# Selective state-space scan, diagonal S5 scan and two top-2 expert mixtures

A Trainium2 kernel in raw Bass, and a series of changes to it. Each change is traced through the code, then its result is given.

The kernel handles eight sequences of 512 steps by 128 channels, one turn of 128 slots each. In every slot an engine first issues its `pair`, the part of the selective scan that belongs to that slot, and `weave` then issues the tasks whose yielded slot has come: `pre_a` prepares the next sequence, while `post` runs layer norms 1 to 4, the two expert mixtures and the diagonal scan of the preceding one. `act` writes the decays into the two-deep PSUM ring `da`, `v` scans them, and `act` refills a ring position only after the `scanned` count allows it. The matrix products listed in `PE_STEPS` pass through three PSUM banks, `H`, `G` and `Y`: `claim` on `pe` waits for the `drained` count of the bank, `got` on the readers waits for its `filled` count, and `before` derives both from the sorted `PE_STEPS`. All other hand-overs are explicit semaphores that count sequences, halves or instructions.

## The inputs

The reference program's inputs, by name, type and shape:

~~~text
L0_attn_a_x: float32 [8, 512, 128]
L0_attn_a_Wi: float32 [128, 512]
L0_attn_a_bi: float32 [512]
L0_attn_a_Wx: float32 [256, 384]
L0_attn_a_bx: float32 [384]
L0_attn_a_Wdt: float32 [64, 256]
L0_attn_a_bdt: float32 [256]
L0_attn_a_A_log: float32 [256, 64]
L0_attn_a_Dp: float32 [256]
L0_attn_a_Wo: float32 [256, 128]
L0_attn_a_bo: float32 [128]
L0_attn_a_gamma: float32 [128]
L0_attn_a_beta: float32 [128]
L0_attn_b_Lambda_re: float32 [64]
L0_attn_b_Lambda_im: float32 [64]
L0_attn_b_B: float32 [64, 128, 2]
L0_attn_b_C: float32 [128, 64, 2]
L0_attn_b_D: float32 [128]
L0_attn_b_log_step: float32 [64, 1]
L0_ffn_Wg: float32 [128, 8]
L0_ffn_W1: float32 [8, 128, 256]
L0_ffn_W2: float32 [8, 128, 256]
L0_ffn_W3: float32 [8, 256, 128]
~~~

## The kernel

This version passes the check below. Parts that the changes do not touch are left out, as marked.

~~~python
from contextlib import ExitStack
import concourse.bass as bass
from concourse import mybir
ALU = mybir.AluOpType
ACT = mybir.ActivationFunctionType
F32 = mybir.dt.float32
BF16 = mybir.dt.bfloat16
I32 = mybir.dt.int32
AX_X = mybir.AxisListType.X
NB, L, D = 8, 512, 128
DI, NS = 256, 64
E, HID = 8, 256
TT = L // 128
PAIRS = DI // 2
HALF = PAIRS // 2
QUADS, PER_QUAD = 4, 16
EPS = 1e-5
LOWEST = -1e30
DUOS, DUO_HALF = PAIRS // 2, PAIRS // 4
D_RING, W_RING, H_RING = 2, 3, 4
CHUNKS, PER_CHUNK = 4, 4
SUM_AT = 6
Y_LAG = 4
ADD_LAG = 1
PI = 3.141592653589793
MOE_AT = {1: 26, 2: 92}
QUARTER_SLOTS = {1: 7, 2: 7}
def tile_at(m, j):
    return QUARTER_SLOTS[m] * j // 4
def output_at(m, e):
    return tile_at(m, 2 * e + 1) + 1 + Y_LAG
S5_AT = MOE_AT[1] + output_at(1, E - 1) + ADD_LAG + 1
GATES_AT, RES_AT = 24, 36
MATRICES_AT = 46
PRE_AT = 61
LN_AT = [PRE_AT - 8, 7, 17, S5_AT, MOE_AT[2] - 10]
RSTD_LAG, NORM_LAG = 4, 6
ROUTE = 14
EARLY_LOADS, LATE_LOADS = 20, 15
GAP_TILE = 2
PE_STEPS = [
    (5, "post", "Y", "z"), (MOE_AT[1] - 1, "post", "Y", "x1T"), (MOE_AT[1], "post", "Y", "lg1"),
    (S5_AT + 8, "post", "Y", "uT"), (S5_AT + 10, "post", "H", "P1"), (S5_AT + 10, "post", "Y", "P2"),
    (S5_AT + 17, "post", "H", "s5"), (S5_AT + 20, "post", "Y", "s5t"),
    (MOE_AT[2] - 2, "post", "Y", "x3T"), (MOE_AT[2], "post", "Y", "lg2"),
] + [(PRE_AT + _n, "pre", _b, _name) for _n, _b, _name in (
    (0, "H", "xnT"), (2, "G", "in0"), (3, "H", "in1"), (5, "G", "in2"), (6, "H", "in3"), (10, "G", "draw"),
    (11, "H", "Bp"), (12, "G", "C0"), (13, "H", "C1"), (16, "G", "dt0"), (17, "H", "dt1"))]
for _m, _s in MOE_AT.items():
    PE_STEPS += [(_s + tile_at(_m, _j), "post", "H", f"h{_m}_{_j}") for _j in range(2 * E)]
    PE_STEPS += [(_s + tile_at(_m, _j) + 1, "post", "G", f"g{_m}_{_j}") for _j in range(2 * E)]
    PE_STEPS += [(_s + output_at(_m, _e), "post", "Y", f"y{_m}_{_e}") for _e in range(E)]
PE_STEPS.sort(key=lambda s: (s[0], s[1] != "post"))
SLOT = {name: slot for slot, _, _, name in PE_STEPS}
BANK = {name: bank for _, _, bank, name in PE_STEPS}
def tile_of(k):
    return k // HALF, (k % HALF) // QUADS, k % QUADS
def before_in_ring(duo, ring):
    return duo - ring if duo >= ring else max(d for d in range(DUOS) if d % ring == duo % ring) - DUOS
def moe_pe(m):
    return sorted([(MOE_AT[m], "lg", 0)] + [(MOE_AT[m] + tile_at(m, j), "h", j) for j in range(2 * E)]
                  + [(MOE_AT[m] + tile_at(m, j) + 1, "g", j) for j in range(2 * E)]
                  + [(MOE_AT[m] + output_at(m, e), "y", e) for e in range(E)], key=lambda s: s[0])
def moe_v(m):
    return sorted([(MOE_AT[m] + tile_at(m, j) + 1, "h", j) for j in range(2 * E)]
                  + [(MOE_AT[m] + tile_at(m, j) + 2, "g", j) for j in range(2 * E)]
                  + [(MOE_AT[m] + output_at(m, e) + 1 + ADD_LAG, "y", e) for e in range(E)], key=lambda s: s[0])
class Turn:
    def __init__(self, b, pre, post, pres, posts):
        self.b, self.pre, self.post, self.pres, self.posts = b, pre, post, pres, posts
    def before(self, name):
        bank = BANK[name]
        steps = [s for s in PE_STEPS if s[2] == bank]
        per = {kind: sum(s[1] == kind for s in steps) for kind in ("pre", "post")}
        here = [s[3] for s in steps if (s[1] == "pre" and self.pre) or (s[1] == "post" and self.post)]
        return 1 + self.pres * per["pre"] + self.posts * per["post"] + here.index(name)
def both(one, other):
    left = [[next(g), g] for g in (one, other)]
    while left:
        first = min(left, key=lambda n: n[0])
        yield first[0]
        first[0] = next(first[1], None)
        left = [n for n in left if n[0] is not None]
def known(n, below):
    return isinstance(n, int) and n < below
def weave(pair, tasks):
    todo = [[t, next(t, None)] for t in tasks]
    for slot in range(PAIRS if pair else 0):
        pair(slot)
        for t in todo:
            while t[1] is not None and t[1] <= slot:
                t[1] = next(t[0], None)
    while any(t[1] is not None for t in todo):
        t = min((t for t in todo if t[1] is not None), key=lambda t: t[1])
        t[1] = next(t[0], None)
def hybrid_kernel(nc, x, Wi, bi, Wx, bx, Wdt, bdt, A_log, Dp, Wo, bo, gamma, beta, Lre, Lim, SB, SC, SD, log_step,
                  Wg, W1, W2, W3, c_ident, c_sel, c_wsum, c_rev, u_rows, out):
    d_rows = nc.dram_tensor("d_rows", (NB, DI, L), F32, kind="Internal").ap()
    b_rows = nc.dram_tensor("b_rows", (NB, NS, L), F32, kind="Internal").ap()
    with ExitStack() as ctx:
        def sb(name, shape, dt=F32):
            return ctx.enter_context(nc.sbuf_tensor(name, shape, dt))
        def sem(name):
            return ctx.enter_context(nc.semaphore(name))
        wi = sb("wi", [128, 2 * DI]); wx = sb("wx", [128, 2, 2 * NS + DI])
        wdt = sb("wdt", [NS, DI]); wo = sb("wo", [128, 2, D]); wg = sb("wg", [128, E])
        w1 = sb("w1", [128, E, HID]); w2 = sb("w2", [128, E, HID]); w3 = sb("w3", [128, E, 2, D])
        ident = sb("ident", [128, 128])
        wsum = sb("wsum", [128, 32])
        rev = sb("rev", [128, E])
        hbi = sb("hbi", [128, 4]); bxd = sb("bxd", [NS, 1]); bxb = sb("bxb", [NS, 1]); bxc = sb("bxc", [128, 2])
        bdts = sb("bdts", [128, 2]); dps_ = sb("dps_", [128, 2]); bcs = sb("bcs", [128, 3, D])
        one_col = sb("one_col", [128, 1]); mhalf = sb("mhalf", [128, TT]); minus = sb("minus", [128, TT])
        al = sb("al", [128, 2 * QUADS, PER_QUAD]); nega = al
        s5p = sb("s5p", [128, 3]); s5w = sb("s5w", [128, 32]); s5i = sb("s5i", [128, 1], I32)
        mb = sb("mb", [128, 2, 128]); mc = sb("mc", [128, 2, 128])
        cosT = sb("cosT", [128, L]); sinT = sb("sinT", [128, L]); rT = sb("rT", [128, L]); sdt = sb("sdt", [128, 1])
        xnew = sb("xnew", [128, TT, D]); xn = sb("xn", [128, TT, D]); xnT = sb("xnT", [128, L])
        th = sb("th", [128, 2, L]); vh = sb("vh", [128, 2, L]); spa, du, dl = th, th, vh
        xs = sb("xs", [128, 2, L]); sres = sb("sres", [128, 2, L])
        draw = sb("draw", [NS, L]); btmp = sb("btmp", [NS, L]); cm = sb("cm", [128, 2, L])
        dr = sb("dr", [128, 2, QUADS, L]); ur = sb("ur", [128, 2, QUADS, L]); br = sb("br", [128, PER_QUAD, L])
        cg = sb("cg", [128, 2, L]); xd = sb("xd", [128, 2, L]); resa = sb("resa", [128, TT, D])
        w = sb("w", [128, W_RING, 2, L]); h = sb("h", [128, H_RING, 2, L])
        y3 = sb("y3", [128, 2, L])
        z = sb("z", [128, TT, D]); x1 = sb("x1", [128, TT, D]); nrm = sb("nrm", [128, TT, D]); nT = sb("nT", [128, L])
        bst = sb("bst", [128, 5, TT, 6]); bag = sb("bag", [128, 5, TT, 2]); var = sb("var", [128, 5, TT]); rs = sb("rs", [128, 5, TT]); nm = sb("nm", [128, 5, TT])
        lg = sb("lg", [128, TT, E]); rt = sb("rt", [128, 6, TT, E]); rc = sb("rc", [128, 4, TT])
        tq = sb("tq", [128, 2, L]); sq = sb("sq", [128, 2, L]); aq = sb("aq", [128, 4, L])
        rows, ones1 = aq[0:1, 0, 0:3 * D].rearrange("a (n c) -> a n c", n=3), aq[0:1, 1, 0:128]
        sbt, sct = z[0:NS, 0:2, :].rearrange("p a c -> p (a c)").rearrange("p (h j) -> p h j", j=2), z[:, 2, :].rearrange("p (n j) -> p n j", j=2)
        bb, cc = nrm[0:NS, :, :], x1[:, 0:2, :].rearrange("p j (c n) -> p j c n", c=2)
        zt = [tq[:, 0, :], tq[:, 1, :], sq[:, 0, :], sq[:, 1, :]]
        yT = zt[2]
        banks = {n: ctx.enter_context(nc.psum_tensor("bank" + n, [128, 512], F32)) for n in "HGY"}
        da = [ctx.enter_context(nc.psum_tensor(f"da{j}", [128, 2, 512], F32)) for j in range(D_RING)]
        ys = ctx.enter_context(nc.psum_tensor("ys", [128, 512], F32))
# ... lines 138 to 159 left out
        def turns(eng, pre_a, scan, post):
            weave(None, [pre_a(Turn(-1, True, False, 0, 0))])
            scan(Turn(0, True, False, 1, 0))
            with eng.Fori(1, NB - 1) as b:
                scan(Turn(b, True, True, b + 1, b - 1))
            scan(Turn(NB - 1, False, True, NB, NB - 2))
            weave(None, [post(Turn(NB, False, True, NB, NB - 1))])
        def tasks_of(t, pre_a, post, extra=()):
            return ([post(t)] if t.post else []) + ([pre_a(t)] if t.pre else []) + list(extra)
        @block.sync
        def _(sp):
            loaded = []
            def load(dst, src):
                loaded.append(sp.dma_start(dst, src).then_inc(loads if len(loaded) < EARLY_LOADS else late_loads, 16))
            def load_columns(dst, src, at, n):
                for m in range(n):
                    load(dst[:, m:m + 1], src[at + 128 * m:at + 128 * (m + 1)].rearrange("(p a) -> p a", a=1))
# ... lines 177 to 204 left out
            def store_b(t):
                i = t.b + 1
                sp.wait_ge(drained[BANK["Bp"]], t.before("Bp") + 1)
                sp.nop(nofuse=True)
                sp.dma_start(b_rows[i], btmp[:, :]).then_inc(b_stored, 16)
            def store_steps(t, half):
                i = t.b + 1
                for n, rows_ in enumerate((d_rows, u_rows)):
                    if n == 0:
                        sp.wait_ge(drained[BANK[f"dt{half}"]], t.before(f"dt{half}") + 1)
                    else:
                        sp.wait_ge(inputs_ready, 2 * i + half + 1)
                    sp.nop(nofuse=True)
                    sp.dma_start(rows_[i, 128 * half:128 * half + 128, :].rearrange("(i q) t -> q i t", q=QUADS), (dl, du)[n][:, half, :]).then_inc(steps_stored[half], 16)
# ... lines 219 to 229 left out
            def load_b(i, chunk):
                sp.wait_ge(b_stored, 16 * i + 16)
                sp.nop(nofuse=True)
                if not known(i, 1):
                    sp.wait_ge(product_ready, DUOS * (i - 1) + DUO_HALF + 2 * PER_CHUNK * (chunk + 1))
                    sp.nop(nofuse=True)
                src = b_rows[i].rearrange("(j n) t -> j (n t)", j=QUADS)[:, PER_CHUNK * chunk * L:PER_CHUNK * (chunk + 1) * L]
                sp.dma_start(br[:, PER_CHUNK * chunk:PER_CHUNK * (chunk + 1), :].rearrange("p n t -> p (n t)"),
                             src.unsqueeze(0).to_broadcast([32, QUADS, PER_CHUNK * L])).then_inc(b_in[chunk], 16)
            def pre_a(t):
                i = t.b + 1
                first = known(t.b, 0)
                if not first:
                    yield PRE_AT - 14
                    sp.wait_ge(normed[0], 4 * i)
                    sp.nop(nofuse=True)
                    sp.dma_start(xnew[:, :, :], x[i].rearrange("(a p) c -> p a c", p=128)).then_inc(x_in, 16)
                yield SLOT["Bp"] + 4
                store_b(t)
                yield HALF + 18
                for chunk in range(CHUNKS if first else 1):
                    load_b(i, chunk)
                yield SLOT["dt1"] + 10
                store_steps(t, 0)
                yield SLOT["dt1"] + 12
                load_steps(i, 0)
                yield SLOT["dt1"] + 14
                store_steps(t, 1)
                if first:
                    load_steps(i, 1)
                else:
                    for chunk in (1, 2):
                        yield HALF + 18 + 16 * chunk
                        load_b(i, chunk)
            def post(t):
                c = t.b - 1
                yield 0
                if not known(c, 1):
                    sp.wait_ge(x_out, 16 * c)
                    sp.nop(nofuse=True)
                sp.dma_start(x1[:, :, :], x[c].rearrange("(a p) c -> p a c", p=128)).then_inc(residual_in, 16)
                yield PAIRS - 1
                sp.wait_ge(sequence_done, c + 1)
                sp.nop(nofuse=True)
                sp.dma_start(out[c].rearrange("(a p) c -> p a c", p=128), x1[:, :, :]).then_inc(x_out, 16)
            def scan(t):
                def pair(k):
                    if k == 0 and not known(t.b, 1):
                        load_b(t.b, CHUNKS - 1)
                        load_steps(t.b, 1)
                weave(pair, tasks_of(t, pre_a, post))
# ... lines 281 to 288 left out
        def _(pe):
            def claim(t, name):
                pe.wait_ge(drained[BANK[name]], t.before(name))
                return banks[BANK[name]]
            def is_filled(t, name, ins):
                ins.then_inc(filled[BANK[name]], 1)
            def turn_tiles(t, name, src):
                p = claim(t, name)
                for a in range(TT):
                    ins = nc.tensor.transpose(p[:, a * 128:(a + 1) * 128], src(a), ident[:, :])
                is_filled(t, name, ins)
# ... lines 300 to 315 left out
            def pre_a(t):
                i = t.b + 1
                yield SLOT["xnT"]
                pe.wait_ge(normed[0], 4 * i + 4)
                turn_tiles(t, "xnT", lambda a: xn[:, a, :])
                for m in range(4):
                    yield SLOT[f"in{m}"]
                    p = claim(t, f"in{m}")
                    if m == 0:
                        pe.wait_ge(drained[BANK["xnT"]], t.before("xnT") + 1)
                    is_filled(t, f"in{m}", nc.tensor.matmul(p[:, :], wi[:, m * 128:(m + 1) * 128], xnT[:, :],
                                                            start=True, stop=True))
                for name, lhs in (("draw", lambda k: wx[:, k, 0:NS]), ("Bp", lambda k: wx[:, k, NS:2 * NS]),
                                  ("C0", lambda k: wx[:, k, 2 * NS:2 * NS + 128]),
                                  ("C1", lambda k: wx[:, k, 2 * NS + 128:2 * NS + 256])):
                    yield SLOT[name]
                    p = claim(t, name)
                    if name == "draw":
                        for m in range(2):
                            pe.wait_ge(drained[BANK[f"in{m}"]], t.before(f"in{m}") + 1)
                    o = p[0:NS, :] if name in ("draw", "Bp") else p[:, :]
                    for k in range(2):
                        ins = nc.tensor.matmul(o, lhs(k), xs[:, k, :], start=(k == 0), stop=(k == 1))
                    is_filled(t, name, ins)
                for m in range(2):
                    yield SLOT[f"dt{m}"]
                    p = claim(t, f"dt{m}")
                    if m == 0:
                        pe.wait_ge(drained[BANK["draw"]], t.before("draw") + 1)
                    is_filled(t, f"dt{m}", nc.tensor.matmul(p[:, :], wdt[:, m * 128:(m + 1) * 128], draw[:, :],
                                                            start=True, stop=True))
            def moe(t, m):
                c = t.b - 1
                lnk = {1: 2, 2: 4}[m]
                yield SLOT[f"x{2 * m - 1}T"]
                pe.wait_ge(normed[lnk], 4 * c + 4)
                turn_tiles(t, f"x{2 * m - 1}T", lambda a: nrm[:, a, :])
                for slot, name, n in moe_pe(m):
                    yield slot
                    if name == "lg":
                        p = claim(t, f"lg{m}")
                        for a in range(TT):
                            ins = nc.tensor.matmul(p[:, a * E:(a + 1) * E], nT[:, a * 128:(a + 1) * 128], wg[:, :],
                                                   start=True, stop=True)
                        is_filled(t, f"lg{m}", ins)
                    elif name in "hg":
                        p, wt = claim(t, f"{name}{m}_{n}"), w1 if name == "h" else w2
                        is_filled(t, f"{name}{m}_{n}", nc.tensor.matmul(p[:, :], wt[:, n // 2, n % 2 * 128:n % 2 * 128 + 128],
                                                                        nT[:, :], start=True, stop=True))
                    else:
                        p = claim(t, f"y{m}_{n}")
                        pe.wait_ge(drained[BANK[f"g{m}_{2 * n + 1}"]], t.before(f"g{m}_{2 * n + 1}") + 1)
                        if n == 0:
                            pe.wait_ge(outputs_scaled, 1)
                        for a in range(TT):
                            for k in range(2):
                                ins = nc.tensor.matmul(p[:, a * 128:(a + 1) * 128], aq[:, (2 * n + k) % 4, a * 128:(a + 1) * 128],
                                                       w3[:, n, k, :], start=(k == 0), stop=(k == 1))
                        is_filled(t, f"y{m}_{n}", ins)
            def post(t):
                c = t.b - 1
                yield SLOT["z"]
                p = claim(t, "z")
                pe.wait_ge(ys_taken, 2 * c + 2)
                for a in range(TT):
                    for k in range(2):
                        ins = nc.tensor.matmul(p[:, a * 128:(a + 1) * 128], y3[:, k, a * 128:(a + 1) * 128], wo[:, k, :],
                                               start=(k == 0), stop=(k == 1))
                is_filled(t, "z", ins)
                yield from moe(t, 1)
                yield SLOT["uT"]
                pe.wait_ge(normed[3], 4 * c + 4)
                turn_tiles(t, "uT", lambda a: nrm[:, a, :])
                yield SLOT["P1"]
                for k, name in enumerate(("P1", "P2")):
                    p = claim(t, name)
                    if k == 0:
                        pe.wait_ge(drained[BANK["uT"]], t.before("uT") + 1)
                    is_filled(t, name, nc.tensor.matmul(p[:, :], mb[:, k, :], nT[:, :], start=True, stop=True))
                yield SLOT["s5"]
                p = claim(t, "s5")
                pe.wait_ge(real_ready, c + 1)
                nc.tensor.matmul(p[:, :], mc[:, 0, :], zt[0], start=True, stop=False)
                pe.wait_ge(drained[BANK["P2"]], t.before("P2") + 1)
                is_filled(t, "s5", nc.tensor.matmul(p[:, :], mc[:, 1, :], zt[1], start=False, stop=True))
                yield SLOT["s5t"]
                pe.wait_ge(drained[BANK["s5"]], t.before("s5") + 1)
                turn_tiles(t, "s5t", lambda a: yT[:, a * 128:(a + 1) * 128])
                yield from moe(t, 2)
# ... lines 405 to 414 left out
                def pair(k):
                    if k % 4 == SUM_AT % 4 and k >= SUM_AT:
                        sum_states((k - SUM_AT) // 4)
                def tail():
                    yield PAIRS
                    for group in range((PAIRS - 1 - SUM_AT) // 4 + 1, PAIRS // 4):
                        sum_states(group)
# ... lines 422 to 424 left out
        def _(act):
            A = nc.scalar.activation
            def got(t, name):
                act.wait_ge(filled[BANK[name]], t.before(name) + 1)
                return banks[BANK[name]]
            def copy_out(t, name, dst, src=None, func=ACT.Copy, **kw):
                p = got(t, name)
                A(dst, p[:, :] if src is None else src(p), func, **kw).then_inc(drained[BANK[name]], 1)
            act.wait_ge(loads, 16 * EARLY_LOADS)
            A(al[:, :, :], al[:, :, :], ACT.Exp).then_inc(setup_a, 1)
            act.wait_ge(setup_done, 1)
            def diagonal_setup():
                yield 1
                act.wait_ge(late_loads, 16 * LATE_LOADS)
                A(s5w[:, 0:1], s5p[:, 2:3], ACT.Exp).then_inc(diagonal_a, 1)
                yield 8
                act.wait_ge(angles_ready, 1)
                A(s5w[:, 3:4], s5w[:, 2:3], ACT.Exp).then_inc(diagonal_a, 1)
                A(s5w[:, 6:7], s5w[:, 4:5], ACT.Sin).then_inc(diagonal_a, 1)
                A(s5w[:, 7:8], s5w[:, 5:6], ACT.Sin).then_inc(diagonal_a, 1)
            def normalize(k, i, at, src, dst):
                yield at + NORM_LAG
                act.wait_ge(rstd_ready[k], 3 * i + 3)
                for a in range(TT):
                    A(dst[:, a, :], src[:, a, :], ACT.Identity, bias=nm[:, k, a:a + 1], scale=rs[:, k, a:a + 1]).then_inc(normed[k], 1)
            def pre_a(t):
                i = t.b + 1
                yield from normalize(0, i, LN_AT[0], xnew, xn)
                yield SLOT["xnT"] + 1
                copy_out(t, "xnT", xnT[:, :])
                for m in range(4):
                    yield SLOT[f"in{m}"] + 1
                    p = got(t, f"in{m}")
                    if m >= 2:
                        act.wait_ge(drained[BANK[f"in{m - 2}"]], t.before(f"in{m - 2}") + 1)
                    elif not known(i, 1):
                        act.wait_ge(steps_stored[m], 32 * i)
                    A(th[:, m % 2, :], p[:, :], ACT.Tanh, bias=hbi[:, m:m + 1], scale=0.5).then_inc(tanh_ready, 1)
                    A(p[:, :], p[:, :], ACT.Identity, bias=hbi[:, m:m + 1], scale=0.5).then_inc(biased_ready, 1)
                yield SLOT["draw"] + 1
                copy_out(t, "draw", draw[:, :], lambda p: p[0:NS, :], ACT.Identity, bias=bxd[:, 0:1])
                yield SLOT["Bp"] + 1
                if not known(i, 1):
                    act.wait_ge(b_stored, 16 * i)
                    act.wait_ge(gate_ready, 2 * i)
                copy_out(t, "Bp", btmp[:, :], lambda p: p[0:NS, :], ACT.Identity, bias=bxb[:, 0:1])
                for m in range(2):
                    yield SLOT[f"C{m}"] + 1
                    copy_out(t, f"C{m}", cm[:, m, :], None, ACT.Identity, bias=bxc[:, m:m + 1])
                for m in range(2):
                    yield SLOT[f"dt{m}"] + 1
                    p = got(t, f"dt{m}")
                    act.wait_ge(drained[BANK[f"in{m + 2}"]], t.before(f"in{m + 2}") + 1)
                    A(spa[:, m, :], p[:, :], ACT.Abs, bias=bdts[:, m:m + 1]).then_inc(abs_ready, 1)
                    A(p[:, :], p[:, :], ACT.Relu, bias=bdts[:, m:m + 1]).then_inc(relu_ready, 1)
                yield SLOT["dt1"] + 2
                act.wait_ge(abs_ready, 2 * i + 2)
                A(spa[:, :, :], spa[:, :, :], ACT.Exp, scale=-1.0).then_inc(exp_ready, 1)
                yield SLOT["dt1"] + 4
                act.wait_ge(exp_ready, i + 1)
                A(spa[:, :, :], spa[:, :, :], ACT.Ln, bias=one_col[:, 0:1]).then_inc(log_ready, 1)
            def moe(t, m):
                c = t.b - 1
                yield SLOT[f"x{2 * m - 1}T"] + 1
                copy_out(t, f"x{2 * m - 1}T", nT[:, :])
                for j in range(2 * E):
                    yield SLOT[f"h{m}_{j}"] + 1
                    p = got(t, f"h{m}_{j}")
                    if j >= 2:
                        act.wait_ge(drained[BANK[f"h{m}_{j - 2}"]], t.before(f"h{m}_{j - 2}") + 1)
                    A(tq[:, j % 2, :], p[:, :], ACT.Tanh, scale=0.5).then_inc(hidden_tanh_ready, 1)
                    if j == GAP_TILE:
                        act.wait_ge(gap_ready, 2 * c + m)
                        A(rc[:, 2, :], rc[:, 3, :], ACT.Tanh, scale=0.5).then_inc(gap_tanh_ready, 1)
            def post(t):
                c = t.b - 1
                yield from normalize(1, c, LN_AT[1], z, nrm)
                yield from normalize(2, c, LN_AT[2], x1, nrm)
                yield from moe(t, 1)
                yield from normalize(3, c, LN_AT[3], x1, nrm)
                yield SLOT["uT"] + 1
                copy_out(t, "uT", nT[:, :])
                yield from normalize(4, c, LN_AT[4], x1, nrm)
                yield from moe(t, 2)
            def skips(t):
                b = t.b
                for half in range(2):
                    yield GATES_AT + 3 * half
                    if half == 0 and not known(b, 1):
                        act.wait_ge(ys_taken, 2 * b)
                    A(xd[:, half, :], xs[:, half, :], ACT.Copy, scale=dps_[:, half:half + 1]).then_inc(skip_ready, 1)
            def scan(t):
                def pair(k):
                    half, n, q = tile_of(k)
                    duo = k // 2
                    if k % HALF == 0:
                        act.wait_ge(delta_in[half], 16 * t.b + 16)
                    if k % 2 == 0 and not known(DUOS * t.b + duo, D_RING):
                        act.wait_ge(scanned, DUOS * t.b + duo - D_RING + 1)
                    A(da[duo % D_RING][:, k % 2, 1:L], dr[:, half, q, 1:L], ACT.Exp,
                      scale=nega[:, QUADS * half + q, n:n + 1]).then_inc(decay_ready, 1)
                weave(pair, [skips(t)] + tasks_of(t, pre_a, post, [diagonal_setup()] if known(t.b, 1) else []))
            turns(act, pre_a, scan, post)
        @block.gpsimd
        def _(pool):
            G = nc.gpsimd
            def rstd(k, i, at):
                yield at
                pool.wait_ge(variance_ready[k], i + 1)
                G.tensor_tensor(rs[:, k, :], var[:, k, :], mhalf[:, :], ALU.pow).then_inc(rstd_ready[k], 1)
                pool.wait_ge(rstd_ready[k], 3 * i + 1)
                G.tensor_tensor(nm[:, k, :], bag[:, k, :, 0], rs[:, k, :], ALU.mult).then_inc(rstd_ready[k], 1)
                pool.wait_ge(rstd_ready[k], 3 * i + 2)
                G.tensor_tensor(nm[:, k, :], nm[:, k, :], minus[:, :], ALU.mult).then_inc(rstd_ready[k], 1)
            pool.wait_ge(loads, 16 * EARLY_LOADS)
            pool.wait_ge(late_loads, 16 * LATE_LOADS)
            flat3 = w3[:, :, :, :].rearrange('p e k c -> p (e k c)')
            G.tensor_scalar(flat3, flat3, 0.25, None, ALU.mult).then_inc(outputs_scaled, 1)
            pool.wait_ge(setup_done, 1)
            def pre_a(t):
                i = t.b + 1
                yield from rstd(0, i, LN_AT[0] + RSTD_LAG)
                for half in range(2):
                    yield SLOT["dt1"] + 11 + 2 * half
                    if half == 0:
                        for m in range(4):
                            pool.wait_ge(drained[BANK[f"in{m}"]], t.before(f"in{m}") + 1)
                    pool.wait_ge(drained[BANK[f"dt{half}"]], t.before(f"dt{half}") + 1)
                    G.tensor_tensor(du[:, half, :], dl[:, half, :], xs[:, half, :], ALU.mult).then_inc(inputs_ready, 1)
            def post(t):
                c = t.b - 1
                yield from rstd(1, c, LN_AT[1] + RSTD_LAG)
                pool.wait_ge(residual_in, 16 * c + 16)
                G.tensor_tensor(x1[:, :, :], x1[:, :, :], bcs[:, 2:3, :].to_broadcast([128, TT, D]), ALU.add).then_inc(shifted_ready, 1)
                yield LN_AT[1] + NORM_LAG + 3
                pool.wait_ge(normed[1], 4 * c + 4)
                G.tensor_tensor(nrm[:, :, :], nrm[:, :, :], bcs[:, 1:2, :].to_broadcast([128, TT, D]), ALU.mult).then_inc(scaled_ready, 1)
                pool.wait_ge(scaled_ready, c + 1)
                pool.wait_ge(shifted_ready, c + 1)
                G.tensor_tensor(x1[:, :, :], nrm[:, :, :], x1[:, :, :], ALU.add).then_inc(x1_ready, 1)
                yield from rstd(2, c, LN_AT[2] + RSTD_LAG)
                yield from rstd(3, c, LN_AT[3] + RSTD_LAG)
                yield from rstd(4, c, LN_AT[4] + RSTD_LAG)
            def gates(t):
                b = t.b
                for half in range(2):
                    yield GATES_AT + 3 + 3 * half
                    if half == 0:
                        if not known(b, 1):
                            pool.wait_ge(ys_taken, 2 * b)
                        pool.wait_ge(c_ready, b + 1)
                    G.tensor_tensor(cg[:, half, :], cm[:, half, :], sres[:, half, :], ALU.mult).then_inc(gate_ready, 1)
                    yield GATES_AT + 4 + 3 * half
                    pool.wait_ge(skip_ready, 2 * b + half + 1)
# ... lines 579 to 582 left out
                pool.wait_ge(normed[0], 4 * b + 4)
                G.tensor_tensor(resa[:, :, :], xn[:, :, :], bcs[:, 0:1, :].to_broadcast([128, TT, D]), ALU.add).then_inc(res_ready, 1)
            def scan(t):
                def pair(k):
# ... lines 587 to 602 left out
        def _(v):
            V = nc.vector
            step = [0]
            def got(t, name):
                v.wait_ge(filled[BANK[name]], t.before(name) + 1)
                return banks[BANK[name]]
            def drain(name, ins):
                ins.then_inc(drained[BANK[name]], 1)
            def chain(ins):
                step[0] += 1
                ins.then_inc(setup_chain, 1)
                v.wait_ge(setup_chain, step[0])
            chain(V.memset(one_col[:, :], 1.0))
            chain(V.memset(mhalf[:, :], -0.5))
            chain(V.memset(minus[:, :], -1.0))
            chain(V.memset(ones1, 1.0))
            v.sem_inc(ones_ready, 1)
            v.wait_ge(loads, 16 * EARLY_LOADS)
            chain(V.tensor_scalar(hbi[:, :], hbi[:, :], 0.5, None, ALU.mult))
            for j in range(D_RING):
                chain(V.memset(da[j][:, :, 0:1], 0.0))
# ... lines 624 to 626 left out
            v.wait_ge(rows_spread, 1)
            chain(V.tensor_copy(bcs[:, :, :].rearrange("p n c -> p (n c)"), banks["H"][:, 0:3 * D]))
            for n in "HG":
                v.sem_inc(drained[n], 1)
            v.sem_inc(setup_done, 1)
            def diagonal_setup():
                S = lambda n: s5w[:, n:n + 1]
# ... lines 634 to 721 left out
            def pre_a(t):
                i = t.b + 1
                yield LN_AT[0]
                v.wait_ge(x_in, 16 * i + 16)
                yield from moments(0, i, LN_AT[0], xnew)
                for m in range(4):
                    yield SLOT[f"in{m}"] + 2
                    if m == 0 and not known(i, 1):
                        v.wait_ge(gate_ready, 2 * i)
                        v.wait_ge(direct_ready, 2 * i)
                    v.wait_ge(tanh_ready, 4 * i + m + 1)
                    v.wait_ge(biased_ready, 4 * i + m + 1)
                    dst = xs[:, m, :] if m < 2 else sres[:, m - 2, :]
                    drain(f"in{m}", V.scalar_tensor_tensor(dst, th[:, m % 2, :], 1.0, banks[BANK[f"in{m}"]][:, :], ALU.add, ALU.mult))
                for m in range(2):
                    yield SLOT["dt1"] + 7 + 2 * m
                    v.wait_ge(relu_ready, 2 * i + m + 1)
                    v.wait_ge(log_ready, i + 1)
                    drain(f"dt{m}", V.tensor_tensor(dl[:, m, :], spa[:, m, :], banks[BANK[f"dt{m}"]][:, :], ALU.add))
                for m in range(2):
                    v.wait_ge(drained[BANK[f"C{m}"]], t.before(f"C{m}") + 1)
                v.sem_inc(c_ready, 1)
            def take_sums(b, half, t, at):
                yield at
                v.wait_ge(summed, PAIRS // 4 * b + HALF // 4 * (half + 1))
                v.wait_ge(gate_ready, 2 * b + half + 1)
                v.wait_ge(direct_ready, 2 * b + half + 1)
                if half == 0 and t.post:
                    v.wait_ge(filled[BANK["z"]], t.before("z") + 1)
                V.tensor_tensor(ys[:, :], ys[:, :], cg[:, half, :], ALU.mult).then_inc(sums_gated, 1)
                yield at + 1
                v.wait_ge(sums_gated, 2 * b + half + 1)
                V.tensor_tensor(y3[:, half, :], ys[:, :], xd[:, half, :], ALU.add).then_inc(ys_taken, 1)
            def routing(t, m):
# ... lines 756 to 760 left out
                def link(ins):
                    done[0] += 1
                    ins.then_inc(routed, 1)
                    v.wait_ge(routed, r0 + done[0])
                def R(n):
                    if n in (1, 3, 5):
                        return rt[:, n, :, :]
                    return p[:, TT * E * (n + 1):TT * E * (n + 2)].rearrange("p (a e) -> p a e", e=E)
                largest = [rc[:, 0, :], p[:, 256:256 + TT], rc[:, 1, :]]
                spread = lambda ap: ap.unsqueeze(2).to_broadcast([128, TT, E])
                revb = rev[:, :].unsqueeze(1).to_broadcast([128, TT, E])
                logits = p[:, 0:TT * E].rearrange("p (a e) -> p a e", e=E)
                src = logits
                for n in range(2):
                    link(V.tensor_reduce(largest[n], src, AX_X, ALU.max))
                    link(V.tensor_tensor(R(0), src, spread(largest[n]), ALU.is_equal))
                    link(V.tensor_tensor(R(0), R(0), revb, ALU.mult))
                    yield SLOT[f"lg{m}"] + 2 + 2 * n
                    link(V.tensor_reduce(largest[2], R(0), AX_X, ALU.max))
                    link(V.tensor_tensor(R(1 + n), R(0), spread(largest[2]), ALU.is_equal))
                    if n == 0:
                        link(V.scalar_tensor_tensor(R(3), R(1), LOWEST, logits, ALU.mult, ALU.add))
                        src = R(3)
                        yield SLOT[f"lg{m}"] + 3
                V.tensor_tensor(rc[:, 3, :], largest[1], largest[0], ALU.subtract).then_inc(gap_ready, 1)
                link(V.tensor_tensor(R(4), R(2), R(1), ALU.subtract))
                link(V.tensor_tensor(R(5), R(2), R(1), ALU.add))
                yield SLOT[f"lg{m}"] + 6
                v.wait_ge(gap_tanh_ready, 2 * c + m)
                link(V.tensor_tensor(R(4), R(4), spread(rc[:, 2, :]), ALU.mult))
                drain(f"lg{m}", V.tensor_tensor(rt[:, 0, :, :], R(4), R(5), ALU.add))
                v.wait_ge(drained[BANK[f"lg{m}"]], t.before(f"lg{m}") + 1)
                assert done[0] == ROUTE, done[0]
            def moe_tiles(t, m):
                c = t.b - 1
                n0 = (TT - 1) * E * (2 * c + m - 1)
                for slot, name, n in moe_v(m):
                    yield slot
# ... lines 799 to 809 left out
                    else:
                        p = got(t, f"y{m}_{n}")
                        if n == 0:
                            v.wait_ge(drained[BANK[f"lg{m}"]], t.before(f"lg{m}") + 1)
                        if n >= 1:
                            v.wait_ge(added, n0 + (TT - 1) * n)
                            v.wait_ge(drained["Y"], t.before(f"y{m}_{n - 1}") + 1)
                        for a in range(TT):
                            ins = V.scalar_tensor_tensor(x1[:, a, :], p[:, a * 128:(a + 1) * 128], rt[:, 0, a, n:n + 1],
                                                         x1[:, a, :], ALU.mult, ALU.add)
                            if a < TT - 1:
                                ins.then_inc(added, 1)
                        drain(f"y{m}_{n}", ins)
                v.wait_ge(added, n0 + (TT - 1) * E)
                v.wait_ge(drained["Y"], t.before(f"y{m}_{E - 1}") + 1)
            def post(t):
                c = t.b - 1
                yield from take_sums(c, 1, t, 2)
                yield SLOT["z"] + 2
                p = got(t, "z")
                v.wait_ge(res_ready, c + 1)
                drain("z", V.tensor_tensor(z[:, :, :].rearrange("p a c -> p (a c)"), p[:, :],
                                           resa[:, :, :].rearrange("p a c -> p (a c)"), ALU.add))
                v.wait_ge(drained[BANK["z"]], t.before("z") + 1)
                yield from moments(1, c, LN_AT[1], z)
                yield LN_AT[2]
                v.wait_ge(x1_ready, c + 1)
                yield from moments(2, c, LN_AT[2], x1)
                yield from both(moe_tiles(t, 1), routing(t, 1))
                flat = lambda ap: ap[:, :, :].rearrange("p a c -> p (a c)")
                yield from moments(3, c, LN_AT[3], x1)
                yield SLOT["P1"] + 1
                p1, p2 = got(t, "P1"), got(t, "P2")
                drain("P1", V.tensor_tensor(zt[2], p1[:, :], cosT[:, :], ALU.mult))
                V.tensor_tensor(p2[:, :], p2[:, :], sinT[:, :], ALU.mult).then_inc(sin_ready, 1)
                yield SLOT["P1"] + 2
                v.wait_ge(drained[BANK["P1"]], t.before("P1") + 1)
                v.wait_ge(sin_ready, c + 1)
                V.tensor_tensor(p2[:, :], zt[2], p2[:, :], ALU.add).then_inc(turned_ready, 1)
                yield SLOT["P1"] + 3
                v.wait_ge(turned_ready, c + 1)
                V.tensor_tensor_scan(p2[:, :], rT[:, :], p2[:, :], 0.0, ALU.mult, ALU.add).then_inc(diagonal_scanned, 1)
                yield SLOT["P1"] + 4
                v.wait_ge(diagonal_scanned, c + 1)
                V.tensor_tensor(zt[0], p2[:, :], cosT[:, :], ALU.mult).then_inc(real_ready, 1)
                yield SLOT["P1"] + 5
                drain("P2", V.tensor_tensor(zt[1], p2[:, :], sinT[:, :], ALU.mult))
                yield SLOT["s5"] + 1
                p = got(t, "s5")
                drain("s5", V.scalar_tensor_tensor(yT[:, :], nT[:, :], sdt[:, 0:1], p[:, :], ALU.mult, ALU.add))
                yield SLOT["s5t"] + 1
                p = got(t, "s5t")
                drain("s5t", V.tensor_tensor(flat(x1), flat(x1), p[:, :], ALU.add))
                v.wait_ge(drained[BANK["s5t"]], t.before("s5t") + 1)
                yield from moments(4, c, LN_AT[4], x1)
                yield from both(moe_tiles(t, 2), routing(t, 2))
                v.sem_inc(sequence_done, 1)
# ... lines 867 to 882 left out
_INS = ['L0_attn_a_x', 'L0_attn_a_Wi', 'L0_attn_a_bi', 'L0_attn_a_Wx', 'L0_attn_a_bx', 'L0_attn_a_Wdt', 'L0_attn_a_bdt',
# ... lines 884 to 886 left out
def kernel(**inputs):
# ... lines 888 to 900 left out
    for name, a in [(n, inputs[n]) for n in _INS] + list(constants.items()):
        a = _np.ascontiguousarray(a)
        arrays[f"in_{name}_dram"] = a
        args.append(nc.dram_tensor(f"in_{name}_dram", a.shape, _mybir.dt.from_np(a.dtype), kind="ExternalInput").ap())
    args.append(nc.dram_tensor("u_rows", (8, 256, 512), _mybir.dt.float32, kind="Internal").ap())
    args.append(nc.dram_tensor("out_0_dram", (8, 512, 128), _mybir.dt.float32, kind="ExternalOutput").ap())
# ... lines 907 to 910 left out
~~~

## The check

Each version is built for the chip and then run in the instruction-level simulator with its race detector on. The run must end, and the outputs must be finite and agree with the reference within bounds. A version can fail by a data race (a PSUM bank conflict among them), a semaphore race, a deadlock, NaN or inf, wrong values, a read of memory that it has not written, or a refusal by the build. The simulator fills memory that was never written with NaN and refuses most reads of bytes that still belong to an earlier tile.

## Change 1, to the kernel above

~~~diff
--- before.py
+++ after.py
@@ -81,6 +81,8 @@
         yield first[0]
         first[0] = next(first[1], None)
         left = [n for n in left if n[0] is not None]
+def gap_of(p):
+    return p[:, 300:300 + TT]
 def known(n, below):
     return isinstance(n, int) and n < below
 def weave(pair, tasks):
@@ -110,7 +112,7 @@
         rev = sb("rev", [128, E])
         hbi = sb("hbi", [128, 4]); bxd = sb("bxd", [NS, 1]); bxb = sb("bxb", [NS, 1]); bxc = sb("bxc", [128, 2])
         bdts = sb("bdts", [128, 2]); dps_ = sb("dps_", [128, 2]); bcs = sb("bcs", [128, 3, D])
-        one_col = sb("one_col", [128, 1]); mhalf = sb("mhalf", [128, TT]); minus = sb("minus", [128, TT])
+        one_col = sb("one_col", [128, 1]); mhalf = sb("mhalf", [128, TT])
         al = sb("al", [128, 2 * QUADS, PER_QUAD]); nega = al
         s5p = sb("s5p", [128, 3]); s5w = sb("s5w", [128, 32]); s5i = sb("s5i", [128, 1], I32)
         mb = sb("mb", [128, 2, 128]); mc = sb("mc", [128, 2, 128])
@@ -535,7 +537,7 @@
                 pool.wait_ge(rstd_ready[k], 3 * i + 1)
                 G.tensor_tensor(nm[:, k, :], bag[:, k, :, 0], rs[:, k, :], ALU.mult).then_inc(rstd_ready[k], 1)
                 pool.wait_ge(rstd_ready[k], 3 * i + 2)
-                G.tensor_tensor(nm[:, k, :], nm[:, k, :], minus[:, :], ALU.mult).then_inc(rstd_ready[k], 1)
+                G.tensor_scalar(nm[:, k, :], nm[:, k, :], -1.0, None, ALU.mult).then_inc(rstd_ready[k], 1)
             pool.wait_ge(loads, 16 * EARLY_LOADS)
             pool.wait_ge(late_loads, 16 * LATE_LOADS)
             flat3 = w3[:, :, :, :].rearrange('p e k c -> p (e k c)')
@@ -614,7 +616,6 @@
                 v.wait_ge(setup_chain, step[0])
             chain(V.memset(one_col[:, :], 1.0))
             chain(V.memset(mhalf[:, :], -0.5))
-            chain(V.memset(minus[:, :], -1.0))
             chain(V.memset(ones1, 1.0))
             v.sem_inc(ones_ready, 1)
             v.wait_ge(loads, 16 * EARLY_LOADS)
~~~

The change drops the `minus` tile and its memset, negates `nm` in `rstd` with a `tensor_scalar` by -1.0 on the GpSimd engine, and adds a helper `gap_of` that nothing calls yet. Two things are to be checked: whether the in-place negation still runs after the product into `nm` and brings `rstd_ready[k]` to `3 * i + 3`, and whether the `setup_chain` counts stay consistent with one memset fewer.

`rstd` issues three GpSimd instructions, and each adds 1 to `rstd_ready[k]`, so for sequence `i` the count starts at 3i. The product into `nm` waits for `3 * i + 1`, when `rs` is complete. The line `pool.wait_ge(rstd_ready[k], 3 * i + 2)` still stands in front of the negation, so the product has landed when `nm` is read back. The new `tensor_scalar` reads and writes the same [128, 4] slice, takes -1.0 as an immediate and keeps its `.then_inc(rstd_ready[k], 1)`. The count reaches 3i + 3, which is what `normalize` on `act` waits for.

In `chain`, `step[0]` rises by one per call, the call's instruction adds 1 to `setup_chain`, and the wait names that same `step[0]`. `one_col`, `mhalf` and `ones1` are now steps 1, 2 and 3, and `ones_ready` follows the wait for 3. Later calls shift by one on both sides, so every wait has exactly its increments. The allocation, the memset and the operand leave together, and `gap_of` emits no instruction.

Verdict: it passes the check.

Result: the version passed the check.

## Change 2, on top of change 1

~~~diff
--- before.py
+++ after.py
@@ -40,7 +40,7 @@
 GAP_TILE = 2
 PE_STEPS = [
     (5, "post", "Y", "z"), (MOE_AT[1] - 1, "post", "Y", "x1T"), (MOE_AT[1], "post", "Y", "lg1"),
-    (S5_AT + 8, "post", "Y", "uT"), (S5_AT + 10, "post", "H", "P1"), (S5_AT + 10, "post", "Y", "P2"),
+    (S5_AT + 8, "post", "Y", "uT"), (S5_AT + 10, "post", "H", "P1"), (S5_AT + 10, "post", "G", "P2"),
     (S5_AT + 17, "post", "H", "s5"), (S5_AT + 20, "post", "Y", "s5t"),
     (MOE_AT[2] - 2, "post", "Y", "x3T"), (MOE_AT[2], "post", "Y", "lg2"),
 ] + [(PRE_AT + _n, "pre", _b, _name) for _n, _b, _name in (
@@ -81,8 +81,6 @@
         yield first[0]
         first[0] = next(first[1], None)
         left = [n for n in left if n[0] is not None]
-def gap_of(p):
-    return p[:, 300:300 + TT]
 def known(n, below):
     return isinstance(n, int) and n < below
 def weave(pair, tasks):
~~~

The change moves the product `P2` from PSUM bank `Y` to bank `G` in `PE_STEPS` and deletes the unused helper `gap_of`. Two things are to be checked: whether `v` can drain `P2` without needing a `decay_ready` that `act` issues only after `draw`, whose claim of bank `G` now follows `P2`, and whether `before` counts `P2` in the order in which `pe` fills bank `G`.

`S5_AT` is 59, so `pe` issues `P2` in slot 69, and `v` drains it with the `sinT` product at `SLOT["P1"] + 5`, slot 74. `weave` runs `pair(slot)` before the tasks of a slot, so `v` has to scan duo 36, pairs 72 and 73, ahead of that drain. The decay of pair 73 is an instruction of `act`'s slot 73.

In bank `G` the sorted `PE_STEPS` hold `in2` at 66, `P2` at 69 and `draw` at 71. The tasks of `pe` yield the same slots, so `before("draw")` correctly counts `P2` as the fill just ahead of `draw`.

The circle closes in the first turn with both `pre` and `post`, b = 1. `pe` stops in slot 71 at `claim` for `draw`, one drain of `G` short, that of `P2`. `act` has issued pairs 0 to 72 and stops in slot 72, at `SLOT["draw"] + 1`, waiting for `draw` to be filled. Pair 73's decay stands behind that copy, and `v` cannot finish duo 36 without it. `act` waits for `pe`, `pe` for `v`, and `v` for `act`.

Verdict: it deadlocks.

Result: the version deadlocked.

~~~text
DeadlockException: Deadlock detected!
simulate(): machine quiescent with 8 timeline(s) still parked — deadlock:
  Core 0: ACT waits for PE, PE waits for DVE, DVE waits for ACT.
  The program has branches, so an instruction said to be still to come may never run.
  Core 0: ACT is stuck at I-2984 (Activation, kernel.py:432): filledG (Sem101) is 30 and must be >= 31. PE I-733 (Matmult, kernel.py:363) adds 1 on each pass of its loop, and PE is stuck in that loop at I-1079; 103 more instructions would add to it.
  Core 0: PE is stuck at I-1079 (EventSemaphore, just before kernel.py:338): drainedG (Sem104) is 29 and must be >= 30. DVE I-5322 (TensorTensor, kernel.py:808) adds 1 on each pass of its loop, and DVE is stuck in that loop at I-5930; 103 more instructions would add to it.
[cut]
~~~

## Change 3, to the kernel above

~~~diff
--- before.py
+++ after.py
@@ -32,20 +32,20 @@
 S5_AT = MOE_AT[1] + output_at(1, E - 1) + ADD_LAG + 1
 GATES_AT, RES_AT = 24, 36
 MATRICES_AT = 46
-PRE_AT = 61
-LN_AT = [PRE_AT - 8, 7, 17, S5_AT, MOE_AT[2] - 10]
-RSTD_LAG, NORM_LAG = 4, 6
+PRE_AT = 56
+LN_AT = [PRE_AT - 6, 6, 15, S5_AT, MOE_AT[2] - 8]
+RSTD_LAG, NORM_LAG = 6, 6
 ROUTE = 14
 EARLY_LOADS, LATE_LOADS = 20, 15
 GAP_TILE = 2
 PE_STEPS = [
-    (5, "post", "Y", "z"), (MOE_AT[1] - 1, "post", "Y", "x1T"), (MOE_AT[1], "post", "Y", "lg1"),
-    (S5_AT + 8, "post", "Y", "uT"), (S5_AT + 10, "post", "H", "P1"), (S5_AT + 10, "post", "Y", "P2"),
-    (S5_AT + 17, "post", "H", "s5"), (S5_AT + 20, "post", "Y", "s5t"),
+    (4, "post", "Y", "z"), (MOE_AT[1] - 2, "post", "Y", "x1T"), (MOE_AT[1], "post", "Y", "lg1"),
+    (S5_AT + 6, "post", "Y", "uT"), (S5_AT + 8, "post", "H", "P1"), (S5_AT + 8, "post", "Y", "P2"),
+    (S5_AT + 14, "post", "H", "s5"), (S5_AT + 17, "post", "Y", "s5t"),
     (MOE_AT[2] - 2, "post", "Y", "x3T"), (MOE_AT[2], "post", "Y", "lg2"),
 ] + [(PRE_AT + _n, "pre", _b, _name) for _n, _b, _name in (
-    (0, "H", "xnT"), (2, "G", "in0"), (3, "H", "in1"), (5, "G", "in2"), (6, "H", "in3"), (10, "G", "draw"),
-    (11, "H", "Bp"), (12, "G", "C0"), (13, "H", "C1"), (16, "G", "dt0"), (17, "H", "dt1"))]
+    (0, "H", "xnT"), (2, "G", "in0"), (3, "H", "in1"), (6, "G", "in2"), (7, "H", "in3"), (10, "G", "draw"),
+    (12, "G", "C0"), (13, "H", "Bp"), (15, "H", "C1"), (15, "G", "dt0"), (19, "H", "dt1"))]
 for _m, _s in MOE_AT.items():
     PE_STEPS += [(_s + tile_at(_m, _j), "post", "H", f"h{_m}_{_j}") for _j in range(2 * E)]
     PE_STEPS += [(_s + tile_at(_m, _j) + 1, "post", "G", f"g{_m}_{_j}") for _j in range(2 * E)]
~~~

The change moves the pre-pass, normalization and diagonal steps to other slots, raises `RSTD_LAG` to 6, and lists `C0` before `Bp` in `PE_STEPS`. Two things are to be checked: whether `pe` and `act`, whose code still takes `Bp` before `C0`, use each bank in the order `before` counts, and whether waits now sharing a slot, on `rstd_ready`, `normed` and `x1_ready`, form no cycle.

The sorted steps give bank `G` the order `in0` 58, `in2` 62, `draw` 66, `C0` 68, `dt0` 71, and bank `H` the order `in3` 63, `P1` 67, `Bp` 69, `C1` 71, `s5` 73, `dt1` 75. `pe` yields 69 for `Bp` and then 68 for `C0`; `weave` serves a yield already past at once, so both issue in slot 69. They use different banks: on `G`, `C0` still lies between `draw` and `dt0`, and on `H`, `Bp` precedes `C1`. `act` copies both in slot 70 and `C1` in slot 72, so each bank is used in the counted order.

`rstd` and `normalize` now share slot `at + 6`. There `pool` needs `variance_ready` from `v`, `act` needs `rstd_ready` from `pool`, and `pe` needs `normed` from `act` in slots 56, 65 and 90; these edges run one way. `v` waits for `x1_ready` in slot 15 with `moments(1, c, LN_AT[1], z)` already issued. `pool` gives it in slot 15 from `normed[1]`, made in `act`'s slot 12, which needs `scanned` only through duo 4, pairs 8 and 9. No edge returns to work behind a wait.

Verdict: it passes the check.

Result: the version passed the check.

## Change 4, on top of change 3

~~~diff
--- before.py
+++ after.py
@@ -21,10 +21,11 @@
 CHUNKS, PER_CHUNK = 4, 4
 SUM_AT = 6
 Y_LAG = 4
-ADD_LAG = 1
+ADD_LAG = 0
+ACT_LAG, TANH_LAG = 3, 2
 PI = 3.141592653589793
-MOE_AT = {1: 26, 2: 92}
-QUARTER_SLOTS = {1: 7, 2: 7}
+MOE_AT = {1: 23, 2: 87}
+QUARTER_SLOTS = {1: 8, 2: 8}
 def tile_at(m, j):
     return QUARTER_SLOTS[m] * j // 4
 def output_at(m, e):
@@ -325,9 +326,8 @@
                         pe.wait_ge(drained[BANK["xnT"]], t.before("xnT") + 1)
                     is_filled(t, f"in{m}", nc.tensor.matmul(p[:, :], wi[:, m * 128:(m + 1) * 128], xnT[:, :],
                                                             start=True, stop=True))
-                for name, lhs in (("draw", lambda k: wx[:, k, 0:NS]), ("Bp", lambda k: wx[:, k, NS:2 * NS]),
-                                  ("C0", lambda k: wx[:, k, 2 * NS:2 * NS + 128]),
-                                  ("C1", lambda k: wx[:, k, 2 * NS + 128:2 * NS + 256])):
+                for name, lhs in (("draw", lambda k: wx[:, k, 0:NS]), ("C0", lambda k: wx[:, k, 2 * NS:2 * NS + 128]),
+                                  ("Bp", lambda k: wx[:, k, NS:2 * NS]), ("C1", lambda k: wx[:, k, 2 * NS + 128:2 * NS + 256])):
                     yield SLOT[name]
                     p = claim(t, name)
                     if name == "draw":
@@ -450,10 +450,10 @@
             def pre_a(t):
                 i = t.b + 1
                 yield from normalize(0, i, LN_AT[0], xnew, xn)
-                yield SLOT["xnT"] + 1
+                yield SLOT["xnT"] + ACT_LAG
                 copy_out(t, "xnT", xnT[:, :])
                 for m in range(4):
-                    yield SLOT[f"in{m}"] + 1
+                    yield SLOT[f"in{m}"] + ACT_LAG
                     p = got(t, f"in{m}")
                     if m >= 2:
                         act.wait_ge(drained[BANK[f"in{m - 2}"]], t.before(f"in{m - 2}") + 1)
@@ -461,34 +461,37 @@
                         act.wait_ge(steps_stored[m], 32 * i)
                     A(th[:, m % 2, :], p[:, :], ACT.Tanh, bias=hbi[:, m:m + 1], scale=0.5).then_inc(tanh_ready, 1)
                     A(p[:, :], p[:, :], ACT.Identity, bias=hbi[:, m:m + 1], scale=0.5).then_inc(biased_ready, 1)
-                yield SLOT["draw"] + 1
+                yield SLOT["draw"] + ACT_LAG
                 copy_out(t, "draw", draw[:, :], lambda p: p[0:NS, :], ACT.Identity, bias=bxd[:, 0:1])
-                yield SLOT["Bp"] + 1
-                if not known(i, 1):
-                    act.wait_ge(b_stored, 16 * i)
-                    act.wait_ge(gate_ready, 2 * i)
-                copy_out(t, "Bp", btmp[:, :], lambda p: p[0:NS, :], ACT.Identity, bias=bxb[:, 0:1])
                 for m in range(2):
-                    yield SLOT[f"C{m}"] + 1
+                    if m == 1:
+                        yield SLOT["Bp"] + ACT_LAG
+                        if not known(i, 1):
+                            act.wait_ge(b_stored, 16 * i)
+                            act.wait_ge(gate_ready, 2 * i)
+                        copy_out(t, "Bp", btmp[:, :], lambda p: p[0:NS, :], ACT.Identity, bias=bxb[:, 0:1])
+                    yield SLOT[f"C{m}"] + ACT_LAG
+                    if m == 0 and not known(i, 1):
+                        act.wait_ge(gate_ready, 2 * i)
                     copy_out(t, f"C{m}", cm[:, m, :], None, ACT.Identity, bias=bxc[:, m:m + 1])
                 for m in range(2):
-                    yield SLOT[f"dt{m}"] + 1
+                    yield SLOT[f"dt{m}"] + ACT_LAG
                     p = got(t, f"dt{m}")
                     act.wait_ge(drained[BANK[f"in{m + 2}"]], t.before(f"in{m + 2}") + 1)
                     A(spa[:, m, :], p[:, :], ACT.Abs, bias=bdts[:, m:m + 1]).then_inc(abs_ready, 1)
                     A(p[:, :], p[:, :], ACT.Relu, bias=bdts[:, m:m + 1]).then_inc(relu_ready, 1)
-                yield SLOT["dt1"] + 2
+                yield SLOT["dt1"] + ACT_LAG + 1
                 act.wait_ge(abs_ready, 2 * i + 2)
                 A(spa[:, :, :], spa[:, :, :], ACT.Exp, scale=-1.0).then_inc(exp_ready, 1)
-                yield SLOT["dt1"] + 4
+                yield SLOT["dt1"] + ACT_LAG + 2
                 act.wait_ge(exp_ready, i + 1)
                 A(spa[:, :, :], spa[:, :, :], ACT.Ln, bias=one_col[:, 0:1]).then_inc(log_ready, 1)
             def moe(t, m):
                 c = t.b - 1
-                yield SLOT[f"x{2 * m - 1}T"] + 1
+                yield SLOT[f"x{2 * m - 1}T"] + ACT_LAG
                 copy_out(t, f"x{2 * m - 1}T", nT[:, :])
                 for j in range(2 * E):
-                    yield SLOT[f"h{m}_{j}"] + 1
+                    yield SLOT[f"h{m}_{j}"] + TANH_LAG
                     p = got(t, f"h{m}_{j}")
                     if j >= 2:
                         act.wait_ge(drained[BANK[f"h{m}_{j - 2}"]], t.before(f"h{m}_{j - 2}") + 1)
@@ -502,7 +505,7 @@
                 yield from normalize(2, c, LN_AT[2], x1, nrm)
                 yield from moe(t, 1)
                 yield from normalize(3, c, LN_AT[3], x1, nrm)
-                yield SLOT["uT"] + 1
+                yield SLOT["uT"] + ACT_LAG
                 copy_out(t, "uT", nT[:, :])
                 yield from normalize(4, c, LN_AT[4], x1, nrm)
                 yield from moe(t, 2)
@@ -545,7 +548,7 @@
                 i = t.b + 1
                 yield from rstd(0, i, LN_AT[0] + RSTD_LAG)
                 for half in range(2):
-                    yield SLOT["dt1"] + 11 + 2 * half
+                    yield SLOT["dt1"] + 12 + half
                     if half == 0:
                         for m in range(4):
                             pool.wait_ge(drained[BANK[f"in{m}"]], t.before(f"in{m}") + 1)
@@ -785,7 +788,7 @@
                 V.tensor_tensor(rc[:, 3, :], largest[1], largest[0], ALU.subtract).then_inc(gap_ready, 1)
                 link(V.tensor_tensor(R(4), R(2), R(1), ALU.subtract))
                 link(V.tensor_tensor(R(5), R(2), R(1), ALU.add))
-                yield SLOT[f"lg{m}"] + 6
+                yield SLOT[f"lg{m}"] + 5
                 v.wait_ge(gap_tanh_ready, 2 * c + m)
                 link(V.tensor_tensor(R(4), R(4), spread(rc[:, 2, :]), ALU.mult))
                 drain(f"lg{m}", V.tensor_tensor(rt[:, 0, :, :], R(4), R(5), ALU.add))
@@ -824,7 +827,7 @@
                 v.wait_ge(drained["Y"], t.before(f"y{m}_{E - 1}") + 1)
             def post(t):
                 c = t.b - 1
-                yield from take_sums(c, 1, t, 2)
+                yield from take_sums(c, 1, t, 1)
                 yield SLOT["z"] + 2
                 p = got(t, "z")
                 v.wait_ge(res_ready, c + 1)
~~~

The change respaces the expert tiles, delays `act`'s copies by `ACT_LAG` and its tanh by `TANH_LAG`, and issues `C0` before `Bp`. Two things are to be checked: whether each wait of `pe` or `v` on a later `act` slot is met without a `scanned` count that `v` has yet to give, and whether `C0`'s write of `cm` waits for the gates' last read of it.

At an even slot s `act` waits for `scanned` through duo s/2 - 2, that is pairs up to s - 3, and `v` issues the pair of a slot before its tasks. `v` takes `in0` to `in3` in slots 60, 61, 64 and 65, and `act` supplies them in 61, 62, 65 and 66. In the first mixture (the second lies 64 slots later) `v` takes hidden tile j in slot 24 + 2j from `act`'s 25 + 2j, and waits for `gap_tanh_ready` in 28 from 29, with `gap_ready` given in 27. `pe` waits in 23, 58, 67, 68, 71, 73 and 87 for copies of `x1T`, `xnT`, `uT`, `draw`, `Bp`, `C1` and `x3T` made in 24, 59, 68, 69, 72, 74 and 88. The lead is one slot each time. In slot s + 1 `act` needs pairs only up to s - 2, which stand ahead of `v`'s wait in slot s.

The gates read `cm` in `G.tensor_tensor(cg[:, half, :], cm[:, half, :], sres[:, half, :], ALU.mult)`, adding 2 to `gate_ready` per sequence. Before copying `C0` for sequence i, `act` waits for `gate_ready` of `2 * i`, both halves of every earlier sequence. `C1` follows on the same queue.

Verdict: it passes the check.

Result: the version passed the check.
